# Two-layer graph network with dense adjacency and top-four learned neighbours

A Trainium2 kernel in raw Bass, and a series of changes to it. Each change is traced through the code, then its result is given.

The sync engine streams adjacency blocks through the four-slot `ring`; a first sweep sums rows into degrees and forms part of the products, and a second pass over 144 blocks splits each block into high and low float32r parts for the tensor engine. The Vector engine turns each 512-column slab into `z_slab`, whose high and low parts fill `z_hi` and `z_lo`. Every 128-row tile is then scored against all 8192 columns in five chunks, and four neighbours per row are kept, while a quarter of the second layer's product is accumulated, in `bank(7)` for the first twelve slabs, and saved to `partials`. A last pass adds the remaining twelve blocks per slab and the gathered neighbour rows. Counting semaphores order the engines, some of them holding a credit (`TURN`, `HALF_CREDIT`) before the first real increment.

## The inputs

The reference program's inputs, by name, type and shape:

~~~text
x: float32 [8192, 128]
adj: float32 [8192, 8192]
L0_gnn_W1: float32 [128, 128]
L0_gnn_b1: float32 [128]
L0_gnn_W2: float32 [128, 128]
L0_gnn_b2: float32 [128]
~~~

## The kernel

This version passes the check below. Parts that the changes do not touch are left out, as marked.

~~~python
from contextlib import ExitStack
import concourse.bass as bass
import concourse.mybir as mybir
import numpy as np
P = 128
N = 8192
D = 128
TILES = N // P
SLAB = 512
SLABS = N // SLAB
QT = SLAB // P
QUADS = TILES // QT
GROUPS = 8
SPG = SLABS // GROUPS
QPG = QUADS // GROUPS
PREPS = 4
PREP_SLABS = PREPS
PREP_TILES = TILES // PREPS
BATCHES = QUADS // PREPS
PREP_FIRST = 2
PARTS = 4
PART_QUADS = QUADS // PARTS
PART_TILES = TILES // PARTS
RING = 4
BLOCK = QT * SLAB
HALVES = 2
HALF = BLOCK // HALVES
HIGHS = 4
TOPK = 4
PADT = 2
CHUNKS = (((4, False, True), (3, True, False), (4, False, True), (3, True, False), (2, False, False)),
          ((3, True, True), (4, False, True), (3, True, False), (4, False, False), (2, True, False)))
NCHUNKS = len(CHUNKS[0])
CLAMPS = 2
assert all(sum(c[0] for c in cs) == SLABS and sum(c[2] for c in cs) == CLAMPS for cs in CHUNKS)
EARLY = PART_TILES + 4
EARLY_SLABS = (TILES - EARLY) // QT
LAST_QUADS = QUADS - PART_QUADS
EPS_LN = 1e-5
EPS_DIST = 1e-10
SLOPE = 0.1
def build(nc, x, at_blocks, w1, b1, w2, b2, out, w_table, hw2_table, partials):
    f32, f32r, bf16, u32 = mybir.dt.float32, mybir.dt.float32r, mybir.dt.bfloat16, mybir.dt.uint32
    ALU = mybir.AluOpType
    ACT = mybir.ActivationFunctionType
    AX = mybir.AxisListType
# ... lines 47 to 51 left out
    def known(g):
        return QPG * g
    def order1(g):
        n = known(g)
        at_pos = [QUADS - 2 * (n - i) + 1 if g == 1 else (i + 1) * QUADS // n - 1 for i in range(n)]
        others = iter(range(n, QUADS))
        return [(at_pos.index(pos), True) if pos in at_pos else (next(others), False) for pos in range(QUADS)]
    def mults_through(g, pos):
        return sum(mult for _, mult in order1(g)[:pos + 1])
    def mults_before(g):
        return sum(SPG * known(i) for i in range(g))
    MULTS1 = mults_before(GROUPS)
    READS1 = SLABS * QUADS
    blocks2 = [(slab, q) for slab in range(SLABS) for q in range(known(slab // SPG), QUADS)]
    start2 = [[b[0] for b in blocks2].index(slab) for slab in range(SLABS)] + [len(blocks2)]
    READS2 = len(blocks2)
    READS3 = SLABS * PART_QUADS
    assert READS1 % RING == 0 and READS2 % RING == 0 and PART_QUADS == RING == QT
    ADDS = QUADS - 1
    GATHERS = QT * TOPK
    CONSTANTS = 12
    ADD_CREDIT = RING
    MULT_CREDIT = RING
    HALF_CREDIT = HALVES * RING
    TURN = 1
    ctx = ExitStack()
    with ctx:
        def sem(name):
            return ctx.enter_context(nc.semaphore(name))
        place = [-(-nc.sbuf_base // 32) * 32]
        def room(nbytes):
            place[0] += nbytes
            return place[0] - nbytes
        def at(offset, name, shape, dt=f32):
            return nc.alloc_sbuf_tensor_at(name, shape, dt, offset=offset)
        def sb(name, shape, dt=f32):
            size = int(np.prod(shape[1:])) * {f32: 4, f32r: 4, u32: 4, bf16: 2}[dt]
            return at(room(-(-size // 32) * 32), name, shape, dt)
        r1 = room(4 * (N + PADT * P))
        xu = at(r1, "xu", [P, N])
        z_hi = at(r1, "z_hi", [P, N + PADT * P], f32r)
        w_hi = at(r1, "w_hi", [P, TILES, D], f32r)
        r2 = room(4 * (N + PADT * P))
# ... lines 95 to 100 left out
        hw2_out = at(r2 + 18432, "hw2_out", [P, PREP_TILES, D])
        z_lo = at(r2, "z_lo", [P, N + PADT * P], f32r)
        w_lo = at(r2, "w_lo", [P, TILES, D], f32r)
        r3 = room(4 * N)
# ... lines 105 to 117 left out
        part_in = at(r4 + 18432, "part_in", [P, SLAB])
        part_late = at(r4 + 20480, "part_late", [P, (SLABS - EARLY_SLABS) * SLAB])
        rows = [row0, row1]
        r5 = room(4 * RING * BLOCK)
# ... lines 122 to 168 left out
        psum = ctx.enter_context(nc.psum_tensor("psum", [P, 8 * SLAB], f32))
        def bank(i, n=1):
            return psum[:, i * SLAB:(i + n) * SLAB]
# ... lines 172 to 253 left out
        def wait_alone(eng, signal, value):
            eng.wait_ge(signal, value)
            eng.sem_inc(waits_passed, 1)
        def split2(k):
            return k, 16 * ((READS1 + k) // RING + 1), k % RING, k
        def early(slab, pos):
            return (slab * PART_QUADS + (READS2 + pos),
                    slab * (16 * PART_QUADS // RING) + 16 * ((READS1 + READS2 + pos) // RING + 1), pos % RING)
        def split3(slab, pos):
            return (slab * LAST_QUADS + (READS2 + READS3 + pos),
                    slab * (16 * LAST_QUADS // RING) + 16 * ((READS1 + READS2 + READS3 + pos) // RING + 1),
                    pos % RING, slab * LAST_QUADS + (READS2 + pos))
        def arrived(eng, this):
            eng.wait_ge(block_loaded[this[2]], this[1])
        def arrived1(eng, slab, pos):
            eng.wait_ge(block_loaded[pos % RING], slab * (16 * QUADS // RING) + 16 * (pos // RING + 1))
        def products_done(eng, count):
            eng.wait_ge(halves, count * HALVES + HALF_CREDIT)
        def each_tile(eng, tile):
            with eng.Fori(0, PART_TILES // 2 + 1) as pair:
                for u in range(2):
                    tile(lambda k, c=0, u=u: pair * (2 * k) + (u * k + c), u)
            for t in range(PART_TILES + 2, EARLY):
                tile(lambda k, c=0, t=t: t * k + c, t % 2, single=t)
            with eng.Fori(0, EARLY_SLABS) as slab:
                for q in range(QT):
                    tile(lambda k, c=0, q=q: slab * (QT * k) + ((EARLY + q) * k + c), q % 2, slab=slab, q=q)
        block = ctx.enter_context(nc.Block())
        @block.sync
        def _(sp):
# ... lines 284 to 289 left out
            def load(slab, q, slot):
                sp.dma_start(ring[:, slot, :], at_blocks[slab, q, :, :]).then_inc(block_loaded[slot], 16)
# ... lines 292 to 307 left out
            def slot_free(this):
                wait_alone(sp, halves, this[0] * HALVES + (HALF_CREDIT - HALVES * (RING - 1)))
# ... lines 310 to 317 left out
            def reload(slab, pos):
                slot_free(split3(slab, pos))
                load(slab, PART_QUADS + pos, pos % RING)
            def load_early(slab):
                for pos in range(PART_QUADS):
                    slot_free(early(slab, pos))
                    load(slab, pos, pos)
            def store_w(part):
                sp.wait_ge(w_made, part + 1)
                t = slice(part * PART_TILES, (part + 1) * PART_TILES)
                sp.dma_start(w_tiles[:, t, :], w_all[:, t, :] if part else w_first[:, :, :]).then_inc(w_stored, 16)
            def load_x(slab):
                sp.dma_start(xs[:, :].rearrange("p (c d) -> p c d", d=D),
                             x_tiles[:, ds(slab * QT, QT), :]).then_inc(xs_loaded, 16)
            def store_out(slab):
                sp.dma_start(out_tiles[:, ds(slab * QT, QT), :],
                             outs[:, :].rearrange("p (c d) -> p c d", d=D)).then_inc(out_stored, 16)
            def load_part(slab):
                sp.dma_start(part_in[:, :], partials[:, ds(slab * SLAB, SLAB)]).then_inc(part_loaded, 16)
            def store_part(slab):
                wait_alone(sp, part_saved, slab + (1 + TURN))
                sp.dma_start(partials[:, ds(slab * SLAB, SLAB)], part_out[:, :]).then_inc(part_stored, 16)
            load_early(0)
            sp.wait_ge(hw2_stored, 16 * PREPS)
            sp.dma_start(w_first[:, :, :], hw2_tiles[:, 0:PART_TILES, :]).then_inc(hw2_loaded, 16)
            store_w(0)
            with sp.Fori(1, EARLY_SLABS + 1) as slab:
# ... lines 345 to 347 left out
            for part in range(1, PARTS):
                t = slice(part * PART_TILES, (part + 1) * PART_TILES)
                if part == PARTS - 1:
                    load_early(EARLY_SLABS + 1)
                sp.dma_start(w_all[:, t, :], hw2_tiles[:, t, :]).then_inc(hw2_loaded, 16)
            with sp.Fori(EARLY_SLABS + 2, SLABS - 1) as slab:
                load_early(slab)
# ... lines 355 to 357 left out
            for pos in range(LAST_QUADS):
                reload(0, pos)
                if pos == RING:
                    sp.wait_ge(part_saved, SLABS + TURN)
                    sp.dma_start(partials[:, EARLY_SLABS * SLAB:], part_late[:, :]).then_inc(part_stored, 16)
            sp.wait_ge(part_stored, 16 * (EARLY_SLABS + 1 + TURN))
            load_part(0)
            for pos in range(LAST_QUADS):
# ... lines 366 to 368 left out
                if pos == PART_QUADS + 3:
                    sp.wait_ge(oT_ps, 1)
                    load_part(1)
            with sp.Fori(2, SLABS) as slab:
                for pos in range(LAST_QUADS):
                    reload(slab, pos)
# ... lines 375 to 388 left out
            store_out(SLABS - 1)
            sp.wait_ge(w_stored, 16 * PARTS)
            sp.wait_ge(out_stored, 16 * SLABS)
        @block.gpsimd
        def _(pool):
            nc.gpsimd.memset(b2row[:, :], 0.0).then_inc(row0_clear, 1)
            made = [0]
            def constant(ins):
                made[0] += 1
                ins.then_inc(const_made, 1)
                pool.wait_ge(const_made, made[0])
            constant(nc.gpsimd.memset(ident[:, :], 0.0))
            constant(nc.gpsimd.affine_select(out=ident[:, :], in_=ident[:, :], compare_op=ALU.not_equal, fill=1.0,
                                             base=0, pattern=[[-1, P]], channel_multiplier=1))
            constant(nc.gpsimd.memset(ones[:, :], 1.0))
            constant(nc.gpsimd.memset(neg_ones[:, :], -1.0))
            constant(nc.gpsimd.memset(eps_ln[:, :], EPS_LN))
            constant(nc.gpsimd.memset(eps_dist[:, :], EPS_DIST))
            constant(nc.gpsimd.memset(part_rows[:, :], 0.0))
            for r in (0, 32, 64):
                constant(nc.gpsimd.memset(part_rows[r:r + 1, :], 1.0))
            constant(nc.gpsimd.memset(z_hi[:, N:N + PADT * P].bitcast(f32), 0.0))
            constant(nc.gpsimd.memset(z_lo[:, N:N + PADT * P].bitcast(f32), 0.0))
            assert made[0] == CONSTANTS
            def diagonals(slab):
                wait_alone(pool, y_made, slab + 1)
                wait_alone(pool, d_row_ps, slab + TURN)
                nc.gpsimd.tensor_tensor(diag[:, :].rearrange("p (c i) -> p c i", c=QT),
                                        ident[:, :].unsqueeze(1).to_broadcast([P, QT, P]),
                                        deg[:, ds(slab * QT, QT)].unsqueeze(2).to_broadcast([P, QT, P]),
                                        ALU.mult).then_inc(diag_made, 1)
            def z_low(slab):
                wait_alone(pool, z_hi_made, slab + 1)
                nc.gpsimd.tensor_tensor(z_lo[:, ds(slab * SLAB, SLAB)], z_slab[:, :],
                                        z_hi[:, ds(slab * SLAB, SLAB)].bitcast(f32),
                                        ALU.subtract).then_inc(z_made, 1)
            diagonals(0)
            pool.wait_ge(hw2_stored, 16 * PREPS)
            with pool.Fori(1, SLABS) as slab:
                diagonals(slab)
                z_low(slab - 1)
            z_low(SLABS - 1)
            pool.wait_ge(d_row_ps, SLABS + TURN)
            pool.wait_ge(z_made, SLABS)
            for u in range(2):
                for z2, z in ((z2_hi, z_hi), (z2_lo, z_lo)):
                    zt = z[:, u * P:(u + 1) * P].bitcast(f32)
                    nc.gpsimd.tensor_tensor(z2[:, u, :], zt, zt, ALU.add).then_inc(z2_made, 1)
            pool.wait_ge(sq_lo_made, SLABS)
            for u in range(2):
                nc.gpsimd.memset(top_v[u][:, :], 0.0).then_inc(tops_clear, 1)
                nc.gpsimd.memset(top_i[u][:, :], 0).then_inc(tops_clear, 1)
            pool.wait_ge(tops_clear, 4)
            def tile(at_tile, u, slab=None, q=None, single=None):
                wait_alone(pool, row_free, at_tile(1, 1))
                for kept, found in ((v_all, top_v), (i_all, top_i)):
                    nc.gpsimd.tensor_copy(kept[:, ds(at_tile(1), 1), :].rearrange("p a k -> p (a k)"),
                                          found[u][:, 0:TOPK]).then_inc(top_saved, 1)
                start = 0
                for i, (size, _, mine) in enumerate(CHUNKS[u]):
                    if mine:
                        wait_alone(pool, score_saved, at_tile(NCHUNKS, i + 1 + 2))
                        part = rows[u][:, start * SLAB:(start + size) * SLAB]
                        nc.gpsimd.tensor_scalar(part, part, 0.0, None, ALU.min).then_inc(clamped, 1)
                    start += size
                wait_alone(pool, score_ps, at_tile(NCHUNKS, NCHUNKS))
                for z2, z in ((z2_hi, z_hi), (z2_lo, z_lo)):
                    zt = z[:, ds(at_tile(P, 2 * P), P)].bitcast(f32)
                    nc.gpsimd.tensor_tensor(z2[:, u, :], zt, zt, ALU.add).then_inc(z2_made, 1)
            each_tile(pool, tile)
            for u in range(2):
                pool.wait_ge(row_free, TILES + 1 + u)
                nc.gpsimd.tensor_copy(v_all[:, TILES + u, :], top_v[u][:, 0:TOPK]).then_inc(top_saved, 1)
                nc.gpsimd.tensor_copy(i_all[:, TILES + u, :], top_i[u][:, 0:TOPK]).then_inc(top_saved, 1)
            pool.wait_ge(top_saved, 2 * (PADT + TILES))
            pool.wait_ge(w_stored, 16 * PARTS)
            def gathers(slab, first):
                if not first:
                    pool.wait_ge(gathered, slab * (16 * GATHERS))
                    wait_alone(pool, near_made, slab * QT)
                nc.gpsimd.tensor_copy(gather_i[:, :],
                                      i_all[:, ds(slab * QT + PADT, QT), :].rearrange("p a k -> p (a k)")
                                      ).then_inc(gather_i_made, 1)
                wait_alone(pool, gather_i_made, slab + 1)
                for c in range(GATHERS):
                    nc.gpsimd.indirect_dma_start(
                        gat[:, c * D:(c + 1) * D], None, w_table[:, :],
                        bass.IndirectOffsetOnAxis(ap=gather_i[:, c:c + 1], axis=0)).then_inc(gathered, 16)
            gathers(0, True)
# ... lines 478 to 480 left out
        def _(act):
# ... lines 482 to 488 left out
            def root_of(slab):
                act.wait_ge(rowsum_ps, slab + (1 + TURN))
                nc.scalar.activation(root[:, 0:QT], row_ps[:, ds(slab * QT, QT)], ACT.Sqrt).then_inc(root_made, 1)
            def y_high(slab):
                wait_alone(act, y_made, slab + 1)
                nc.scalar.activation(y_hi[:, ds(slab * QT, QT), :], hw1[:, ds(slab * QT, QT), :],
                                     ACT.Copy).then_inc(y_hi_made, 1)
            def normalise(part):
                wait_alone(act, centred, part + 1)
                nc.scalar.activation(square[:, :, :], xn[:, ds(part * PREP_TILES, PREP_TILES), :],
                                     ACT.Square).then_inc(squared, 1)
                act.wait_ge(var_made, part + 1)
                nc.scalar.activation(std[:, :], var[:, :], ACT.Sqrt, bias=eps_ln[:, 0:1],
                                     scale=1.0 / D).then_inc(std_made, 1)
            def prepare(part):
                wait_alone(act, normed, part + 1)
                def relu(b):
                    nc.scalar.activation(hs[:, :, :], xn[:, ds(b * QT, QT), :], ACT.Relu).then_inc(h_made, 1)
# ... lines 507 to 519 left out
                act.dma_start(hw2_tiles[:, ds(part * PREP_TILES, PREP_TILES), :],
                              hw2_out[:, :, :]).then_inc(hw2_stored, 16)
            def sweep1(g, slab, first=False):
                prep = g * SPG < PREP_SLABS
                if not first:
                    root_of(slab - 1)
                if prep:
                    if not first:
                        wait_alone(act, hw2_stored, slab * 16)
                    normalise(slab)
                if first:
# ... lines 531 to 544 left out
            def high_parts(this):
                arrived(act, this)
                for hf in range(HALVES):
                    act.wait_ge(halves, this[0] * HALVES + (hf + HALF_CREDIT - HIGHS + 1))
                    nc.scalar.activation(a_hi[:, (HALVES * this[2] + hf) % HIGHS, :],
                                         ring[:, this[2], hf * HALF:(hf + 1) * HALF],
                                         ACT.Copy).then_inc(hi_made, 1)
            def split_squares(slab):
                wait_alone(act, sq_ps, slab + 1)
                nc.scalar.activation(nsq[:, ds(slab * SLAB, SLAB)], bank(5), ACT.Copy)
                nc.scalar.activation(sq_col[:, ds(slab * QT, QT)], bank(6)[:, 0:QT], ACT.Copy, scale=-1.0)
                nc.scalar.activation(nsq_col[:, ds(slab * QT, QT)], bank(6)[:, 0:QT],
                                     ACT.Copy).then_inc(sq_hi_made, 1)
                wait_alone(act, sq_rest, slab + (1 + TURN))
                nc.scalar.activation(sq_mid[:, :], rest[:, :], ACT.Copy)
                nc.scalar.activation(nsq[32:64, ds(slab * SLAB, SLAB)], rest[32:64, :],
                                     ACT.Copy).then_inc(sq_mid_made, 1)
            def z_parts(slab):
                wait_alone(act, z_slab_made, slab + 1)
                nc.scalar.activation(z_hi[:, ds(slab * SLAB, SLAB)], z_slab[:, :], ACT.Copy).then_inc(z_hi_made, 1)
                nc.scalar.activation(zsq[:, :], z_slab[:, :], ACT.Square).then_inc(zsq_made, 1)
            for k in range(READS2 + 4):
                if k < READS2:
                    high_parts(split2(k))
                if k - 3 in start2[1:]:
                    split_squares(start2.index(k - 3) - 1)
                if k == 1:
                    root_of(SLABS - 1)
                if k == 4:
                    y_high(SLABS - 1)
                if k - 1 in start2:
                    slab = start2.index(k - 1)
                    if slab:
                        z_parts(slab - 1)
# ... lines 579 to 583 left out
            def similarities(t):
                kv = kern[:, t, :].rearrange("p t k -> p (t k)")
                nc.scalar.activation(kv, v_all[:, PADT + t.start:PADT + t.stop, :].rearrange("p t k -> p (t k)"),
                                     ACT.Sqrt, bias=eps_dist[:, 0:1], scale=-1.0).then_inc(dist_made, 1)
                act.wait_ge(dist_made, 1 + (t.start > 0))
                nc.scalar.activation(kv, kv, ACT.Exp, scale=-0.5).then_inc(kern_made, 1)
            def roots(t):
                act.wait_ge(sum2_made, 1 + (t.start > 0))
                nc.scalar.activation(root[:, t], rowsum[:, t], ACT.Sqrt).then_inc(root2_made, 1)
            def save_part(slab, ps):
                wait_alone(act, halves, slab * (PART_QUADS * HALVES)
                           + ((READS2 + PART_QUADS) * HALVES + HALF_CREDIT))
                wait_alone(act, part_stored, slab * 16 + 16 * TURN)
                nc.scalar.activation(part_out[:, :], ps, ACT.Copy).then_inc(part_saved, 1)
            def tile(at_tile, u, slab=None, q=None, single=None):
                def negate(i):
                    act.wait_ge(score_saved, at_tile(NCHUNKS, i + 1 + 2))
                    start = sum(c[0] for c in CHUNKS[u][:i])
                    part = rows[u][:, start * SLAB:(start + CHUNKS[u][i][0]) * SLAB]
                    nc.scalar.activation(part, part, ACT.Copy, scale=-1.0).then_inc(negated, 1)
                if single == PART_TILES + 2:
                    act.wait_ge(top_saved, 2 * (PADT + PART_TILES))
                    similarities(slice(0, PART_TILES))
                if single == PART_TILES + 3:
                    roots(slice(0, PART_TILES))
                act.wait_ge(row_free, at_tile(1, 1))
                start = 0
                for i, (size, upper, pools) in enumerate(CHUNKS[u]):
                    if i == NCHUNKS - 1 and q == QT - 1:
                        save_part(slab, bank(7))
                    wait_alone(act, score_ps, at_tile(NCHUNKS, i + 1))
                    nc.scalar.activation(rows[u][:, start * SLAB:(start + size) * SLAB], bank(4 * upper, size),
                                         ACT.Identity if pools else ACT.Relu, scale=1.0 if pools else -1.0,
                                         bias=(nsq_col if pools else sq_col)[:, ds(at_tile(1), 1)]
                                         ).then_inc(score_saved, 1)
                    if i and not CHUNKS[u][i - 1][2] and CHUNKS[u][i - 1][0] == 4:
                        negate(i - 1)
                    if not pools and size < 4:
                        negate(i)
                    start += size
            each_tile(act, tile)
            act.wait_ge(top_saved, 2 * (PADT + TILES))
            similarities(slice(PART_TILES, TILES))
            roots(slice(PART_TILES, TILES))
            for part in range(1, PARTS):
                t = slice(part * PART_TILES, (part + 1) * PART_TILES)
                act.wait_ge(w_made, part + 1)
                nc.scalar.activation(w_hi[:, t, :], w_all[:, t, :], ACT.Copy).then_inc(w_hi_made, 1)
            def save_late(i):
                products_done(act, READS2 + (EARLY_SLABS + i + 1) * PART_QUADS)
                nc.scalar.activation(part_late[:, i * SLAB:(i + 1) * SLAB], bank(7 - i), ACT.Copy).then_inc(part_saved, 1)
            for i in range(SLABS - EARLY_SLABS - 1):
                save_late(i)
            products_done(act, READS2 + READS3)
            act.wait_ge(part_stored, 16 * (EARLY_SLABS + TURN))
            act.wait_ge(w_stored, 16)
            for pos in range(LAST_QUADS):
                high_parts(split3(0, pos))
                if pos == 0:
                    save_late(SLABS - EARLY_SLABS - 1)
            def out_to_sbuf(slab, odd):
                products_done(act, slab * LAST_QUADS + (READS2 + READS3 + LAST_QUADS))
                nc.scalar.activation(oT[:, :], bank(odd), ACT.Copy).then_inc(oT_made, 1)
            def last_pass(slab, odd):
                for pos in range(LAST_QUADS):
                    high_parts(split3(slab, pos))
                    if pos == 1:
                        out_to_sbuf(slab - 1, 1 - odd)
                    if pos == PART_QUADS + 1:
                        act.wait_ge(oT_ps, slab)
            last_pass(1, 1)
            with act.Fori(1, SLABS // 2) as pair:
                for odd in range(2):
                    last_pass(pair * 2 + odd, odd)
            out_to_sbuf(SLABS - 1, 1)
        @block.vector
        def _(dve):
# ... lines 661 to 664 left out
            def step(ins):
                steps[0] += 1
                ins.then_inc(dve_step, 1)
                dve.wait_ge(dve_step, steps[0])
            def inverse_root(dst, src, rt, nt):
                step(nc.vector.reciprocal(dst, rt))
                step(nc.vector.tensor_tensor(nt, dst, dst, ALU.mult))
                step(nc.vector.tensor_tensor(nt, nt, src, ALU.mult))
                step(nc.vector.tensor_scalar(nt, nt, -0.5, 1.5, ALU.mult, ALU.add))
                step(nc.vector.tensor_tensor(dst, dst, nt, ALU.mult))
# ... lines 675 to 690 left out
            LT = PREP_TILES
            for g in range(GROUPS):
                prep = g * SPG < PREP_SLABS
                def sweep1(slab, first=False):
                    if prep:
# ... lines 696 to 698 left out
                        dve.wait_ge(ln_step, slab * 3 + 1)
                        nc.vector.tensor_scalar(mean[:, :], mean[:, :], 1.0 / D, None, ALU.mult).then_inc(ln_step, 1)
                        dve.wait_ge(ln_step, slab * 3 + 2)
                        nc.vector.tensor_tensor(xq, xq, mean[:, :].unsqueeze(2).to_broadcast([P, LT, D]),
                                                ALU.subtract).then_inc(centred, 1)
                    arrived1(dve, slab, 0)
                    arrived1(dve, slab, 1)
                    dve.wait_ge(folded, slab * 2 + TURN)
                    nc.vector.tensor_tensor(acc[:, :], ring[:, 0, :], ring[:, 1, :], ALU.add).then_inc(added, 1)
                    for pos in range(2, QUADS):
                        arrived1(dve, slab, pos)
                        dve.wait_ge(added, slab * ADDS + (ADD_CREDIT + pos - 1))
                        nc.vector.tensor_tensor(acc[:, :], acc[:, :], ring[:, pos % RING, :],
                                                ALU.add).then_inc(added, 1)
                        if prep and pos == 3:
                            dve.wait_ge(squared, slab + 1)
                            nc.vector.tensor_reduce(var[:, :], square[:, :, :], AX.X, ALU.add).then_inc(var_made, 1)
                        if pos == 4 and not first:
                            degrees(slab - 1)
                        if prep and pos == 6:
                            dve.wait_ge(std_made, slab + 1)
                            nc.vector.reciprocal(var[:, :], std[:, :]).then_inc(ln_step, 1)
# ... lines 721 to 730 left out
                if g == 0:
                    sweep1(0, True)
                with dve.Fori(max(SPG * g, 1), SPG * (g + 1)) as slab:
                    sweep1(slab)
            def low_parts(this):
                for hf in range(HALVES):
                    here = slice(hf * HALF, (hf + 1) * HALF)
                    dve.wait_ge(hi_made, this[3] * HALVES + (hf + 1))
                    nc.vector.tensor_tensor(ring_lo[:, this[2], here], ring[:, this[2], here],
                                            a_hi[:, (HALVES * this[2] + hf) % HIGHS, :].bitcast(f32),
                                            ALU.subtract).then_inc(lo_made, 1)
            def split_squares(slab):
                if slab:
                    dve.wait_ge(sq_lo_made, slab)
                dve.wait_ge(sq_hi_made, slab + 1)
                nc.vector.tensor_tensor(rest[:, :], bank(5), nsq[:, ds(slab * SLAB, SLAB)],
                                        ALU.subtract).then_inc(sq_rest, 1)
                dve.wait_ge(sq_mid_made, slab + 1)
                dve.wait_ge(sq_rest, slab + (1 + TURN))
                nc.vector.tensor_tensor(nsq[64:96, ds(slab * SLAB, SLAB)], rest[64:96, :], sq_mid[64:96, :],
                                        ALU.subtract).then_inc(sq_lo_made, 1)
            def z_of(slab):
                up = bank(slab % 4)
                dve.wait_ge(d_row_made, slab + (1 + TURN))
                products_done(dve, start2[slab + 1])
                if slab:
                    dve.wait_ge(zsq_made, slab)
                    dve.wait_ge(z_made, slab)
                if slab >= SPG:
                    nc.vector.tensor_tensor(u_sum[:, :], up, xu[:, ds(slab * SLAB, SLAB)],
                                            ALU.add).then_inc(u_step, 1)
                    dve.wait_ge(u_step, slab - (SPG - 1))
                    nc.vector.tensor_tensor(u_sum[:, :], u_sum[:, :], d_row[:, :], ALU.mult).then_inc(z_scaled, 1)
                else:
                    nc.vector.tensor_tensor(u_sum[:, :], up, d_row[:, :], ALU.mult).then_inc(z_scaled, 1)
                dve.wait_ge(z_scaled, slab + 1)
                nc.vector.tensor_scalar(u_sum[:, :], u_sum[:, :], b1c[:, 0:1], None, ALU.add).then_inc(z_shifted, 1)
                dve.wait_ge(z_shifted, slab + 1)
                nc.vector.scalar_tensor_tensor(z_slab[:, :], u_sum[:, :], SLOPE, u_sum[:, :], ALU.mult,
                                               ALU.max).then_inc(z_slab_made, 1)
            dve.wait_ge(partial_saved, SLABS - SPG)
            dve.wait_ge(hw2_stored, 16 * PREPS)
            for k in range(READS2 + 4):
                if k < QUADS:
                    dve.wait_ge(y_hi_made, k + 1)
                    t = slice(k * QT, (k + 1) * QT)
                    nc.vector.tensor_tensor(y_lo[:, t, :], hw1[:, t, :], y_hi[:, t, :].bitcast(f32),
                                            ALU.subtract).then_inc(y_lo_made, 1)
                if k < READS2:
                    low_parts(split2(k))
                if k == 2:
                    degrees(SLABS - 1)
                    nc.vector.tensor_copy(rowsum[:, :], row_ps).then_inc(rowsum_saved, 1)
                if k - 3 in start2[1:]:
                    split_squares(start2.index(k - 3) - 1)
                if k in start2[1:]:
                    z_of(start2.index(k) - 1)
            dve.wait_ge(sq_lo_made, SLABS)
            dve.wait_ge(tops_clear, 4)
            dve.sem_inc(row_free, 2)
            def degrees2(t):
                dve.wait_ge(root2_made, 1 + (t.start > 0))
                inverse_root(deg2[:, t], rowsum[:, t], root[:, t], newton[:, t])
            def sums2(t):
                dve.wait_ge(kern_made, 1 + (t.start > 0))
                step(nc.vector.tensor_reduce(near_sum[:, t], kern[:, t, :], AX.X, ALU.add))
                nc.vector.tensor_tensor(rowsum[:, t], rowsum[:, t], near_sum[:, t], ALU.add).then_inc(sum2_made, 1)
                dve.wait_ge(sum2_made, 1 + (t.start > 0))
            def tile(at_tile, u, slab=None, q=None, single=None):
                if single == PART_TILES + 2:
                    dve.wait_ge(rowsum_saved, 1)
                    sums2(slice(0, PART_TILES))
                if single == PART_TILES + 3:
                    degrees2(slice(0, PART_TILES))
                    dve.wait_ge(hw2_loaded, 16)
                    scale_w(0)
                dve.wait_ge(negated, at_tile(NCHUNKS - CLAMPS, NCHUNKS - CLAMPS))
                wait_alone(dve, clamped, at_tile(CLAMPS, CLAMPS))
                nc.vector.max(top_v[u][:, :], rows[u][:, :]).then_inc(max_found, 1)
                wait_alone(dve, max_found, at_tile(1, 1))
                nc.vector.max_index(top_i[u][:, :], top_v[u][:, :], rows[u][:, :]).then_inc(row_free, 1)
            def scale_w(part):
                t = slice(part * PART_TILES, (part + 1) * PART_TILES)
                w = w_all[:, t, :] if part else w_first[:, :, :]
                nc.vector.tensor_tensor(w, w, deg2[:, t].unsqueeze(2).to_broadcast([P, PART_TILES, D]),
                                        ALU.mult).then_inc(w_made, 1)
            def low_w(part):
                t = slice(part * PART_TILES, (part + 1) * PART_TILES)
                dve.wait_ge(w_hi_made, part)
                nc.vector.tensor_tensor(w_lo[:, t, :], w_all[:, t, :], w_hi[:, t, :].bitcast(f32),
                                        ALU.subtract).then_inc(w_lo_made, 1)
            each_tile(dve, tile)
            sums2(slice(PART_TILES, TILES))
            degrees2(slice(PART_TILES, TILES))
            dve.wait_ge(hw2_loaded, 16 * PARTS)
            for part in range(1, PARTS):
                scale_w(part)
                if part > 1:
                    low_w(part - 1)
            low_w(PARTS - 1)
            def neighbour(slab, c):
                if c == 0:
                    dve.wait_ge(gathered, slab * (16 * GATHERS) + 16 * GATHERS)
                rows_c = gat[:, c * TOPK * D:(c + 1) * TOPK * D]
                g3 = rows_c.rearrange("p (k d) -> p k d", d=D)
                weights = kern[:, ds(slab * QT + c, 1), :].rearrange("p t k -> p (t k)")
                nc.vector.tensor_tensor(g3, g3, weights.unsqueeze(2).to_broadcast([P, TOPK, D]),
# ... lines 838 to 861 left out
            def last_pass(slab):
                for pos in range(LAST_QUADS):
                    low_parts(split3(slab, pos))
                    if 2 <= pos < 2 + QT:
                        neighbour(slab - 1, pos - 2)
                    if QUADS // 2 <= pos < QUADS // 2 + 4:
                        output(slab - 1, pos - QUADS // 2)
# ... lines 869 to 877 left out
        def _(pe):
# ... lines 879 to 886 left out
            def prepare(b):
                pe.wait_ge(h_made, b + 1)
                for c in range(QT):
                    ins = nc.tensor.transpose(bank(4)[:, c * P:(c + 1) * P], hs[:, c, :], ident[:, :])
                ins.then_inc(hT_ps, 1)
                pe.wait_ge(hT_made, b + 1)
                for c in range(QT):
                    ins = nc.tensor.matmul(bank(5, 2)[:, c * 2 * D:(c + 1) * 2 * D], hT[:, c * P:(c + 1) * P],
                                           w12[:, :, :].rearrange("p w d -> p (w d)"), start=True, stop=True)
                ins.then_inc(hw_ps, 1)
            def product(dst, q, slot, first, last):
                for c in range(QT):
                    ins = nc.tensor.matmul(dst, hw1[:, q * QT + c, :], ring[:, slot, c * SLAB:(c + 1) * SLAB],
                                           start=first and c == 0, stop=last and c == QT - 1)
                ins.then_inc(multiplied, 1)
# ... lines 902 to 922 left out
            def split_product(dst, v_hi, v_lo, q, this, first, last):
                for hf in range(HALVES):
# ... lines 925 to 932 left out
                    for c in range(QT // HALVES):
                        t = q * QT + hf * (QT // HALVES) + c
                        i = hf * HALF + c * SLAB
                        ins = nc.tensor.matmul(dst, v_hi[:, t, :], ring_lo[:, this[2], i:i + SLAB], start=False,
                                               stop=last and hf == HALVES - 1 and c == QT // HALVES - 1)
                    ins.then_inc(halves, 1)
            def squares(slab):
                pe.wait_ge(zsq_made, slab + 1)
                pe.wait_ge(sq_rest, slab + TURN)
                nc.tensor.matmul(bank(5), neg_ones[:, :], zsq[:, :], start=True, stop=True)
                for c in range(QT):
                    ins = nc.tensor.matmul(bank(6)[:, c:c + 1], zsq[:, c * P:(c + 1) * P], neg_ones[:, 0:1],
                                           start=True, stop=True)
                ins.then_inc(sq_ps, 1)
            pe.wait_ge(partial_saved, SLABS - SPG)
            for k in range(READS2 + 2):
                if k < READS2:
                    slab, q = blocks2[k]
                    first, last = k == start2[slab], k + 1 == start2[slab + 1]
                    if k < QUADS:
                        pe.wait_ge(y_lo_made, k + 1)
                    if first and slab >= 4:
                        pe.wait_ge(z_scaled, slab - 3)
                    split_product(bank(slab % 4), y_hi, y_lo, q, split2(k), first, last)
# ... lines 957 to 960 left out
                if k - 1 in start2[1:]:
                    squares(start2.index(k - 1) - 1)
            def early_product(dst, slab, q):
                this = early(slab, q)
                arrived(pe, this)
                for c in range(QT):
                    ins = nc.tensor.matmul(dst, w_first[:, q * QT + c, :], ring[:, this[2], c * SLAB:(c + 1) * SLAB],
                                           start=q == 0 and c == 0, stop=q == PART_QUADS - 1 and c == QT - 1)
                ins.then_inc(halves, HALVES)
            def tile(at_tile, u, slab=None, q=None, single=None):
                pe.wait_ge(z2_made, at_tile(2, 2))
                start = 0
                for i, (size, upper, _) in enumerate(CHUNKS[u]):
                    if u == 0 and i == 1:
                        pe.wait_ge(sq_lo_made, SLABS)
                        pe.wait_ge(z_made, SLABS)
                    if i == NCHUNKS - 1 and slab is not None:
                        if q == 0:
                            pe.wait_ge(part_saved, slab + TURN)
                            pe.wait_ge(w_made, 1)
                        early_product(bank(7), slab, q)
                    pe.wait_ge(score_saved, at_tile(NCHUNKS, i + 1))
                    cols = [slice((start + c) * SLAB, (start + c + 1) * SLAB) for c in range(size)]
                    for c, j in enumerate(cols):
                        nc.tensor.matmul(bank(4 * upper + c), z2_hi[:, u, :], z_hi[:, j], start=True, stop=False)
                        nc.tensor.matmul(bank(4 * upper + c), z2_hi[:, u, :], z_lo[:, j], start=False, stop=False)
                    for c, j in enumerate(cols):
                        nc.tensor.matmul(bank(4 * upper + c), z2_lo[:, u, :], z_hi[:, j], start=False, stop=False)
                    for c, j in enumerate(cols):
                        ins = nc.tensor.matmul(bank(4 * upper + c), part_rows[:, :],
# ... lines 991 to 993 left out
            pe.wait_ge(z_scaled, SLABS)
            pe.wait_ge(z_made, CHUNKS[0][0][0])
            each_tile(pe, tile)
            pe.wait_ge(part_saved, EARLY_SLABS + TURN)
            for q in range(PART_QUADS):
                early_product(bank(7), EARLY_SLABS, q)
            pe.wait_ge(score_saved, 2 + TILES * NCHUNKS)
            with pe.Fori(EARLY_SLABS + 1, SLABS) as slab:
                for q in range(PART_QUADS):
                    early_product(psum[:, ds(slab * -SLAB + (EARLY_SLABS + 7) * SLAB, SLAB)], slab, q)
            def transposes(slab, first=False):
                pe.wait_ge(oT_made, slab + 1)
                if not first:
                    pe.wait_ge(outs_made, slab)
                pe.wait_ge(part_loaded, slab * 16 + 16)
# ... lines 1009 to 1013 left out
            def last_pass(slab, odd, first=False):
                for pos in range(LAST_QUADS):
                    split_product(bank(odd), w_hi, w_lo, PART_QUADS + pos, split3(slab, pos), pos == 0,
                                  pos == LAST_QUADS - 1)
                    if pos == PART_QUADS - 1:
                        transposes(slab - 1, first)
            pe.wait_ge(w_lo_made, PARTS - 1)
            for pos in range(LAST_QUADS):
                split_product(bank(0), w_hi, w_lo, PART_QUADS + pos, split3(0, pos), pos == 0, pos == LAST_QUADS - 1)
# ... lines 1023 to 1027 left out
def kernel(x, adj, L0_gnn_W1, L0_gnn_b1, L0_gnn_W2, L0_gnn_b2):
# ... lines 1029 to 1039 left out
    aps = {k: nc.dram_tensor(k, list(a.shape), f32, kind="ExternalInput").ap() for k, a in arrays.items()}
    out = nc.dram_tensor("out", [N, D], f32, kind="ExternalOutput").ap()
    w_table = nc.dram_tensor("w_table", [N, D], f32, kind="Internal").ap()
    partials = nc.dram_tensor("partials", [P, N], f32, kind="Internal").ap()
    hw2_table = nc.dram_tensor("hw2_table", [N, D], f32, kind="Internal").ap()
# ... lines 1045 to 1048 left out
~~~

## The check

Each version is built for the chip and then run in the instruction-level simulator with its race detector on. The run must end, and the outputs must be finite and agree with the reference within bounds. A version can fail by a data race (a PSUM bank conflict among them), a semaphore race, a deadlock, NaN or inf, wrong values, a read of memory that it has not written, or a refusal by the build. The simulator fills memory that was never written with NaN and refuses most reads of bytes that still belong to an earlier tile.

## Change 1, to the kernel above

~~~diff
--- before.py
+++ after.py
@@ -76,6 +76,8 @@
     TURN = 1
     ctx = ExitStack()
     with ctx:
+        def sb(name, shape, dt=f32):
+            return ctx.enter_context(nc.sbuf_tensor(name, shape, dt))
         def sem(name):
             return ctx.enter_context(nc.semaphore(name))
         place = [-(-nc.sbuf_base // 32) * 32]
@@ -410,26 +412,14 @@
             constant(nc.gpsimd.memset(z_hi[:, N:N + PADT * P].bitcast(f32), 0.0))
             constant(nc.gpsimd.memset(z_lo[:, N:N + PADT * P].bitcast(f32), 0.0))
             assert made[0] == CONSTANTS
-            def diagonals(slab):
+            with pool.Fori(0, SLABS) as slab:
                 wait_alone(pool, y_made, slab + 1)
                 wait_alone(pool, d_row_ps, slab + TURN)
                 nc.gpsimd.tensor_tensor(diag[:, :].rearrange("p (c i) -> p c i", c=QT),
                                         ident[:, :].unsqueeze(1).to_broadcast([P, QT, P]),
                                         deg[:, ds(slab * QT, QT)].unsqueeze(2).to_broadcast([P, QT, P]),
                                         ALU.mult).then_inc(diag_made, 1)
-            def z_low(slab):
-                wait_alone(pool, z_hi_made, slab + 1)
-                nc.gpsimd.tensor_tensor(z_lo[:, ds(slab * SLAB, SLAB)], z_slab[:, :],
-                                        z_hi[:, ds(slab * SLAB, SLAB)].bitcast(f32),
-                                        ALU.subtract).then_inc(z_made, 1)
-            diagonals(0)
-            pool.wait_ge(hw2_stored, 16 * PREPS)
-            with pool.Fori(1, SLABS) as slab:
-                diagonals(slab)
-                z_low(slab - 1)
-            z_low(SLABS - 1)
             pool.wait_ge(d_row_ps, SLABS + TURN)
-            pool.wait_ge(z_made, SLABS)
             for u in range(2):
                 for z2, z in ((z2_hi, z_hi), (z2_lo, z_lo)):
                     zt = z[:, u * P:(u + 1) * P].bitcast(f32)
@@ -609,8 +599,6 @@
                 act.wait_ge(row_free, at_tile(1, 1))
                 start = 0
                 for i, (size, upper, pools) in enumerate(CHUNKS[u]):
-                    if i == NCHUNKS - 1 and q == QT - 1:
-                        save_part(slab, bank(7))
                     wait_alone(act, score_ps, at_tile(NCHUNKS, i + 1))
                     nc.scalar.activation(rows[u][:, start * SLAB:(start + size) * SLAB], bank(4 * upper, size),
                                          ACT.Identity if pools else ACT.Relu, scale=1.0 if pools else -1.0,
@@ -621,6 +609,8 @@
                     if not pools and size < 4:
                         negate(i)
                     start += size
+                if q == QT - 1:
+                    save_part(slab, bank(7))
             each_tile(act, tile)
             act.wait_ge(top_saved, 2 * (PADT + TILES))
             similarities(slice(PART_TILES, TILES))
@@ -629,18 +619,13 @@
                 t = slice(part * PART_TILES, (part + 1) * PART_TILES)
                 act.wait_ge(w_made, part + 1)
                 nc.scalar.activation(w_hi[:, t, :], w_all[:, t, :], ACT.Copy).then_inc(w_hi_made, 1)
-            def save_late(i):
+            for i in range(SLABS - EARLY_SLABS):
                 products_done(act, READS2 + (EARLY_SLABS + i + 1) * PART_QUADS)
                 nc.scalar.activation(part_late[:, i * SLAB:(i + 1) * SLAB], bank(7 - i), ACT.Copy).then_inc(part_saved, 1)
-            for i in range(SLABS - EARLY_SLABS - 1):
-                save_late(i)
-            products_done(act, READS2 + READS3)
             act.wait_ge(part_stored, 16 * (EARLY_SLABS + TURN))
             act.wait_ge(w_stored, 16)
             for pos in range(LAST_QUADS):
                 high_parts(split3(0, pos))
-                if pos == 0:
-                    save_late(SLABS - EARLY_SLABS - 1)
             def out_to_sbuf(slab, odd):
                 products_done(act, slab * LAST_QUADS + (READS2 + READS3 + LAST_QUADS))
                 nc.scalar.activation(oT[:, :], bank(odd), ACT.Copy).then_inc(oT_made, 1)
@@ -755,7 +740,6 @@
                 products_done(dve, start2[slab + 1])
                 if slab:
                     dve.wait_ge(zsq_made, slab)
-                    dve.wait_ge(z_made, slab)
                 if slab >= SPG:
                     nc.vector.tensor_tensor(u_sum[:, :], up, xu[:, ds(slab * SLAB, SLAB)],
                                             ALU.add).then_inc(u_step, 1)
@@ -768,6 +752,11 @@
                 dve.wait_ge(z_shifted, slab + 1)
                 nc.vector.scalar_tensor_tensor(z_slab[:, :], u_sum[:, :], SLOPE, u_sum[:, :], ALU.mult,
                                                ALU.max).then_inc(z_slab_made, 1)
+            def z_low(slab):
+                dve.wait_ge(z_hi_made, slab + 1)
+                nc.vector.tensor_tensor(z_lo[:, ds(slab * SLAB, SLAB)], z_slab[:, :],
+                                        z_hi[:, ds(slab * SLAB, SLAB)].bitcast(f32),
+                                        ALU.subtract).then_inc(z_made, 1)
             dve.wait_ge(partial_saved, SLABS - SPG)
             dve.wait_ge(hw2_stored, 16 * PREPS)
             for k in range(READS2 + 4):
@@ -785,6 +774,8 @@
                     split_squares(start2.index(k - 3) - 1)
                 if k in start2[1:]:
                     z_of(start2.index(k) - 1)
+                if k - 1 in start2[1:]:
+                    z_low(start2.index(k - 1) - 1)
             dve.wait_ge(sq_lo_made, SLABS)
             dve.wait_ge(tops_clear, 4)
             dve.sem_inc(row_free, 2)
@@ -822,7 +813,7 @@
             each_tile(dve, tile)
             sums2(slice(PART_TILES, TILES))
             degrees2(slice(PART_TILES, TILES))
-            dve.wait_ge(hw2_loaded, 16 * PARTS)
+            dve.wait_ge(hw2_loaded, 32)
             for part in range(1, PARTS):
                 scale_w(part)
                 if part > 1:
@@ -974,7 +965,7 @@
                     if u == 0 and i == 1:
                         pe.wait_ge(sq_lo_made, SLABS)
                         pe.wait_ge(z_made, SLABS)
-                    if i == NCHUNKS - 1 and slab is not None:
+                    if i == 4 and slab is not None:
                         if q == 0:
                             pe.wait_ge(part_saved, slab + TURN)
                             pe.wait_ge(w_made, 1)
~~~

The change moves `z_low` from Pool to the Vector engine, drops Pool's `z_made` wait, moves `save_part` behind the chunk loop, folds `save_late` into one loop and waits for `hw2_loaded` at 32. Two things are to be checked: whether Pool's first reads of `z_lo` are ordered behind `z_low`, and whether each part of `w_all` has landed before `scale_w` reads it.

Pool's last wait before it reads `z_lo[:, 0:256]` is `pool.wait_ge(d_row_ps, SLABS + TURN)`: one credit and sixteen rows. A row's 512 fp32 columns fill a bank, `psum` has eight, and `z_of` takes every row from the one `d_row[:, :]`, so by the sixteenth row `z_of(6)` has used its own. In the Vector engine's strict FIFO queue (the Trainium skill, "PSUM — Partial Sum Buffer") `z_low(0)` at k = 17 stands ahead of `z_of(6)` at k = 94. These reads are ordered.

SP raises `hw2_loaded` by 16 for `w_first` and by 16 for each of parts 1, 2 and 3 of `w_all`, 64 in all, with no wait on it between the part loads. The Vector engine waits once, at 32, before `scale_w(1)`, `scale_w(2)` and `scale_w(3)`. By the Trainium skill's "DMA: Bandwidth & Descriptors", transfers in flight on one semaphore can fill each other's count. The wait therefore names no transfer, which is a semaphore race. It comes ahead of the second fault, the uncovered reads of parts 1, 2 and 3.

Verdict: it fails with a semaphore race.

Result: the version failed with a semaphore race.

~~~text
SemaphoreRace: DVE (I-7661) waits for semaphore $128 hw2_loaded >= 32, which can be met by SP (I-2005) (incremented it to 32) and also by SP (I-2019) (incremented it to 64): on hardware the wait may pass after either.
~~~

## Change 2, to the kernel above

~~~diff
--- before.py
+++ after.py
@@ -76,6 +76,8 @@
     TURN = 1
     ctx = ExitStack()
     with ctx:
+        def sb(name, shape, dt=f32):
+            return ctx.enter_context(nc.sbuf_tensor(name, shape, dt))
         def sem(name):
             return ctx.enter_context(nc.semaphore(name))
         place = [-(-nc.sbuf_base // 32) * 32]
@@ -410,26 +412,14 @@
             constant(nc.gpsimd.memset(z_hi[:, N:N + PADT * P].bitcast(f32), 0.0))
             constant(nc.gpsimd.memset(z_lo[:, N:N + PADT * P].bitcast(f32), 0.0))
             assert made[0] == CONSTANTS
-            def diagonals(slab):
+            with pool.Fori(0, SLABS) as slab:
                 wait_alone(pool, y_made, slab + 1)
                 wait_alone(pool, d_row_ps, slab + TURN)
                 nc.gpsimd.tensor_tensor(diag[:, :].rearrange("p (c i) -> p c i", c=QT),
                                         ident[:, :].unsqueeze(1).to_broadcast([P, QT, P]),
                                         deg[:, ds(slab * QT, QT)].unsqueeze(2).to_broadcast([P, QT, P]),
                                         ALU.mult).then_inc(diag_made, 1)
-            def z_low(slab):
-                wait_alone(pool, z_hi_made, slab + 1)
-                nc.gpsimd.tensor_tensor(z_lo[:, ds(slab * SLAB, SLAB)], z_slab[:, :],
-                                        z_hi[:, ds(slab * SLAB, SLAB)].bitcast(f32),
-                                        ALU.subtract).then_inc(z_made, 1)
-            diagonals(0)
-            pool.wait_ge(hw2_stored, 16 * PREPS)
-            with pool.Fori(1, SLABS) as slab:
-                diagonals(slab)
-                z_low(slab - 1)
-            z_low(SLABS - 1)
             pool.wait_ge(d_row_ps, SLABS + TURN)
-            pool.wait_ge(z_made, SLABS)
             for u in range(2):
                 for z2, z in ((z2_hi, z_hi), (z2_lo, z_lo)):
                     zt = z[:, u * P:(u + 1) * P].bitcast(f32)
@@ -755,7 +745,6 @@
                 products_done(dve, start2[slab + 1])
                 if slab:
                     dve.wait_ge(zsq_made, slab)
-                    dve.wait_ge(z_made, slab)
                 if slab >= SPG:
                     nc.vector.tensor_tensor(u_sum[:, :], up, xu[:, ds(slab * SLAB, SLAB)],
                                             ALU.add).then_inc(u_step, 1)
@@ -768,6 +757,11 @@
                 dve.wait_ge(z_shifted, slab + 1)
                 nc.vector.scalar_tensor_tensor(z_slab[:, :], u_sum[:, :], SLOPE, u_sum[:, :], ALU.mult,
                                                ALU.max).then_inc(z_slab_made, 1)
+            def z_low(slab):
+                dve.wait_ge(z_hi_made, slab + 1)
+                nc.vector.tensor_tensor(z_lo[:, ds(slab * SLAB, SLAB)], z_slab[:, :],
+                                        z_hi[:, ds(slab * SLAB, SLAB)].bitcast(f32),
+                                        ALU.subtract).then_inc(z_made, 1)
             dve.wait_ge(partial_saved, SLABS - SPG)
             dve.wait_ge(hw2_stored, 16 * PREPS)
             for k in range(READS2 + 4):
@@ -785,6 +779,8 @@
                     split_squares(start2.index(k - 3) - 1)
                 if k in start2[1:]:
                     z_of(start2.index(k) - 1)
+                if k - 1 in start2[1:]:
+                    z_low(start2.index(k - 1) - 1)
             dve.wait_ge(sq_lo_made, SLABS)
             dve.wait_ge(tops_clear, 4)
             dve.sem_inc(row_free, 2)
@@ -974,7 +970,7 @@
                     if u == 0 and i == 1:
                         pe.wait_ge(sq_lo_made, SLABS)
                         pe.wait_ge(z_made, SLABS)
-                    if i == NCHUNKS - 1 and slab is not None:
+                    if i == 4 and slab is not None:
                         if q == 0:
                             pe.wait_ge(part_saved, slab + TURN)
                             pe.wait_ge(w_made, 1)
~~~

The change moves `z_low` from Pool to the Vector engine's block loop, drops the `z_made` waits in `z_of` and on Pool, adds an earlier `sb`, and writes `NCHUNKS - 1` as 4. Two things are to be checked: whether the `z_hi_made` wait in `z_low` can always be met, and whether Pool's first reads of `z_lo` are ordered behind the writes of `z_low`.

`z_low(s)` stands on the Vector engine at k = `start2[s + 1] + 1`, last in its step. The scalar engine's `z_parts(s)`, which raises `z_hi_made` to s + 1, stands at the same k. It needs `z_slab_made` from `z_of(s)`, one Vector step earlier; `high_parts` at k needs products through k - 2, whose low parts are made by Vector step k - 2. At k = 143 the scalar `split_squares(13)` precedes `z_parts(14)`, and its `sq_rest` comes from the Vector `split_squares(13)`, ahead of `z_low(14)`; at k = 145 the next slab repeats that order. The wait is always met.

Pool's reads of `z_lo[:, 0:256]` follow `pool.wait_ge(d_row_ps, SLABS + TURN)`: one credit and sixteen rows. A row's 512 fp32 columns fill a bank; `psum` has eight, and `z_of` takes every row from the one `d_row[:, :]`. Before the sixteenth row, row 7 has replaced row 6 there, behind `z_of(6)`. In the Vector engine's strict FIFO queue (the Trainium skill, "PSUM — Partial Sum Buffer") `z_low(0)` at k = 17 precedes `z_of(6)` at k = 94, so `z_lo` is written first. The same queue puts `z_low(s)` ahead of `z_of(s + 1)`, whose own waits on `z_scaled` and `z_shifted`, raised behind `z_low(s)` and met before `z_slab` is written, replace the dropped `z_made` wait there.

Verdict: it passes the check.

Result: the version passed the check.

## Change 3, to the kernel above

~~~diff
--- before.py
+++ after.py
@@ -755,7 +755,6 @@
                 products_done(dve, start2[slab + 1])
                 if slab:
                     dve.wait_ge(zsq_made, slab)
-                    dve.wait_ge(z_made, slab)
                 if slab >= SPG:
                     nc.vector.tensor_tensor(u_sum[:, :], up, xu[:, ds(slab * SLAB, SLAB)],
                                             ALU.add).then_inc(u_step, 1)
@@ -768,6 +767,11 @@
                 dve.wait_ge(z_shifted, slab + 1)
                 nc.vector.scalar_tensor_tensor(z_slab[:, :], u_sum[:, :], SLOPE, u_sum[:, :], ALU.mult,
                                                ALU.max).then_inc(z_slab_made, 1)
+            def z_low(slab):
+                dve.wait_ge(z_hi_made, slab + 1)
+                nc.vector.tensor_tensor(z_lo[:, ds(slab * SLAB, SLAB)], z_slab[:, :],
+                                        z_hi[:, ds(slab * SLAB, SLAB)].bitcast(f32),
+                                        ALU.subtract).then_inc(z_made, 1)
             dve.wait_ge(partial_saved, SLABS - SPG)
             dve.wait_ge(hw2_stored, 16 * PREPS)
             for k in range(READS2 + 4):
~~~

The change removes the Vector engine's wait on `z_made` from `z_of` and defines a `z_low` function in the Vector block, while Pool's `z_low` stays. Two things are to be checked: whether `z_of` overwrites `z_slab` only after the previous slab's `z_low` has read it, and whether `z_made` rises exactly once per slab.

Pool's `z_low(0)` reads `z_slab` once `z_hi_made` reaches 1, and Pool's loop places it directly behind `diagonals(1)`. The Vector engine writes slab 1 into the same `z_slab` in the `scalar_tensor_tensor` of `z_of(1)`, at k = 32. Ahead of that write stand waits for `d_row_made` at 3, 32 finished products, `zsq_made` at 1, and its own `z_scaled` and `z_shifted` at 2.

`zsq_made` comes from the scalar engine behind its two reads of `z_slab`, so it covers that reader alone. The row behind `d_row_made` is built from slab 1's `diag`, so Pool is known to have finished `diagonals(1)`, the operation just before `z_low(0)`. The signal of `z_low(0)` is `z_made`, and `z_of` no longer waits for it.

The Vector `z_low` is defined, but the block loop under it holds no call. Pool calls its own fifteen times in the loop and once after, so `z_made` rises by 16, one per slab. That count holds; the write of slab 1 into `z_slab` races with Pool's read of slab 0.

Verdict: it fails with a data race.

Result: the version failed with a data race.

~~~text
RaceCondition: Single-core race (core 0)
WRITE(z_slab_84) without proper synchronization with prior op READ(z_slab_84) which is Pool instruction #21, but this WRITE is only synchronized with Pool instructions through #20.
Prior Instruction I-2439 :  PL TensorTensor out=[dt.float32r@z_lo_59_set:R[Pool_tmp_2448][[8448, 128], [1, 512]]] in=[dt.float32@z_slab_84_set:[[512, 128], [1, 512]], dt.float32@z_hi_50_set:R[Pool_tmp_2446][[8448, 128], [1, 512]]] op=AluOpType.subtract  update:S[z_made]++1
[cut]
~~~
